# A change to a kernel

A Trainium2 kernel in raw Bass. Each change is traced through the code before it is run; then its result is given, and at the end why.

## The inputs

The reference program's inputs, by name, type and shape:

~~~text
x: float32 [50000, 128]
src: int32 [25000]
dst: int32 [25000]
edge_attr_32: float32 [25000, 32]
L0_gnn_W1: float32 [128, 256]
L0_gnn_b1: float32 [256]
L0_gnn_Wf1: float32 [256, 256]
L0_gnn_bf1: float32 [256]
L0_gnn_Wf2: float32 [256, 256]
L0_gnn_bf2: float32 [256]
L0_gnn_W2: float32 [256, 128]
L0_gnn_b2: float32 [128]
L1_gnn_Wq: float32 [128, 128]
L1_gnn_bq: float32 [128]
L1_gnn_Wk: float32 [128, 128]
L1_gnn_bk: float32 [128]
L1_gnn_Wv: float32 [128, 128]
L1_gnn_bv: float32 [128]
L1_gnn_We: float32 [32, 128]
L1_gnn_Wskip: float32 [128, 128]
L1_gnn_bskip: float32 [128]
L1_gnn_W1: float32 [128, 128]
L1_gnn_b1: float32 [128]
L1_gnn_W2: float32 [128, 128]
L1_gnn_b2: float32 [128]
~~~

## The kernel

This version passes the check below. Parts that the changes do not touch are left out, as marked.

~~~python
import concourse.bass as bass
from concourse import mybir
F32 = mybir.dt.float32
F32R = mybir.dt.float32r
F16 = mybir.dt.float16
I32 = mybir.dt.int32
ALU = mybir.AluOpType
ACT = mybir.ActivationFunctionType
AX = mybir.AxisListType
P = 128
NODES, EDGES = 50000, 25000
D, H2 = 128, 256
HEADS, HC, ED = 4, 32, 32
TE = -(-EDGES // P)
TL = -(-(-(-NODES // P) - TE) // 8) * 8
TN = TE + TL
SLOTS, NPAD = TE * P, TN * P
# ... lines 18 to 23 left out
def skewed(eng, count, steps, ring=4, unrolled=False):
    most = max(lag for lag, _ in steps)
    head = -(-(most + ring) // ring) * ring
    turns = (count - head) // ring
    def turn(t, residue):
        for lag, body in steps:
            j = t - lag
            if not isinstance(j, int) or 0 <= j < count:
                body(j, (residue - lag) % ring)
    if unrolled or turns < 1:
        for t in range(count + most):
            turn(t, t % ring)
        return
    for t in range(head):
        turn(t, t % ring)
    end = head + ring * turns
    with eng.Fori(head, end - ring + 1, ring) as i:
        for c in range(ring):
            turn(i + c, c)
    for t in range(end, count + most):
        turn(t, t % ring)
# ... lines 45 to 52 left out
class Counts:
    def __init__(self):
        self.total = {}
    def phase(self, count, rates, ring=4):
        return Phase(self, count, rates, ring)
class Phase:
    def __init__(self, counts, count, rates, ring):
        self.counts, self.count, self.ring = counts, count, ring
        self.rate = {name: n for name, n in rates.items() if n}
        self.base = dict(counts.total)
# ... lines 63 to 69 left out
    def at(self, name, j, n=None):
        rate = self.rate[name]
        return j * rate + (self.base.get(name, 0) + (rate if n is None else n))
# ... lines 73 to 75 left out
    def end(self, name):
# ... lines 77 to 81 left out
def staggered(eng, blocks, size, early, steps, unrolled=False):
    def there(b, q):
        return not isinstance(b, int) or (0 <= b < blocks if early[q] else 0 < b <= blocks)
    def turn(b, odd, q):
# ... lines 86 to 94 left out
    end = 4 if unrolled else 4 + (blocks - 4) // 2 * 2
# ... lines 96 to 105 left out
class StaggerPhase:
    def __init__(self, counts, blocks, early, rates):
        self.base, self.rates, self.blocks, self.early = dict(counts.total), rates, blocks, early
        for name, r in rates.items():
            counts.total[name] = counts.total.get(name, 0) + blocks * sum(r)
    def at(self, name, b, q, n=None):
        r = self.rates[name]
        own = r[q] if n is None else n
        late = sum(x for x, e in zip(r, self.early) if not e)
        if isinstance(b, int) and b == 0:
            return self.base.get(name, 0) + sum(x for x, e in zip(r[:q], self.early) if e) + own
        if isinstance(b, int) and b == self.blocks:
            before = sum(x for x, e in zip(r[:q], self.early) if not e)
        else:
            before = sum(r[:q])
        return b * sum(r) + (self.base.get(name, 0) - late + before + own)
# ... lines 122 to 134 left out
    def end(self, name):
        return self.base.get(name, 0) + self.blocks * sum(self.rates[name])
def gnn_kernel(nc, a, out):
    tensors = {}
    def sb(name, shape, dt=F32):
        return nc.alloc_sbuf_tensor(name, list(shape), dt)
    def dram(name, shape, dt=F32):
        return nc.dram_tensor(name, list(shape), dt, kind="Internal").ap()
# ... lines 143 to 146 left out
    S = Sems()
    counts = Counts()
    pos_tab = dram("pos_tab", [NPAD, 2], I32)
    own_tab = dram("own_tab", [NPAD + LATE * P, 2], I32)
    xl_tab = dram("xl_tab", [NPAD, D])
    sum_tab = dram("sum_tab", [TE, P, P])
    deg_tab = dram("deg_tab", [3, SLOTS])
    z_tab = [dram(f"z{i}_tab", [NPAD, H2]) for i in range(4)]
    t_tab = [dram(f"t{i}_tab", [NPAD, H2]) for i in range(4)]
# ... lines 156 to 161 stand in the diff
    ident = sb("ident", [P, P])
    lead = sb("lead", [P, TE])
    carry = sb("carry", [P, TE])
# ... lines 165 to 171 stand in the diff
        tensors[name + "_w"] = sb(name + "_w", [P, ks, width])
    for name, width in (("b1", H2), ("bf1", H2), ("bf2", H2), ("b2", D)):
        tensors[name] = sb(name, [P, width])
    bf2_rows = sb("bf2_rows", [P, H2], F32R)
    psum = [nc.alloc_psum_tensor(f"bank{i}", [P, 512], F32) for i in range(8)]
    from contextlib import ExitStack
    m = dict(locals(), **tensors)
    with ExitStack() as passing:
        def early(name, shape, dt=F32):
            m[name] = passing.enter_context(nc.sbuf_tensor(name, list(shape), dt))
        early("own_key", [P, TE], I32)
# ... lines 183 to 190 stand in the diff
        early("ones_r", [P, P], F32R)
        early("bf2_parts", [P, H2], F32R)
        prepare(nc, a, S, counts, m)
        local_pass(nc, a, S, counts, m)
    with nc.sbuf_tensor("sums_all", [P, TE, P], F32) as sums_all:
        m["sums_all"] = sums_all
        coupled_stages(nc, a, S, counts, m)
        attention(nc, a, S, counts, m)
    return m
def prepare(nc, a, S, counts, m):
    ident, lead, carry, psum = m["ident"], m["lead"], m["carry"], m["psum"]
    from contextlib import ExitStack
    ctx = ExitStack()
# ... lines 204 to 210 stand in the diff
        next_f = sb("next_f", [P, TE])
        dst_hi = sb("dst_hi", [P, TE])
        dst_lo = sb("dst_lo", [P, TE])
# ... lines 214 to 220 left out
        odd_i = sb("odd_i", [P, TN], I32)
        odd_f = sb("odd_f", [P, TN])
        row_f = sb("row_f", [P, TN])
        ones = sb("ones", [P, P])
# ... lines 225 to 257 left out
        pos_rows = sb("pos_rows", [Q, 4, P, 2], I32)
        own_rows = sb("own_rows", [Q, 4, P, 2], I32)
        late_rows = sb("late_rows", [Q, 2, P, 2], I32)
        hot_deg, hot_tile, hot_part = psum[0], psum[1], psum[2]
        turns = TE // 4
        ph = counts.phase(turns, {"hot": 4, "hot_lead": 4, "counted": 4}, ring=2)
        NV = [0]
        with nc.Block() as block:
            @block.sync
            def _(sp):
# ... lines 268 to 275 stand in the diff
                               allow_small_or_imprecise_dtypes=True).then_inc(S["masks"], 1)
                nc.gpsimd.iota(pair_of[:].rearrange("p (j i) -> p j i", i=2), [[1, TE // 2], [0, 2]], base=0,
                               channel_multiplier=0, allow_small_or_imprecise_dtypes=True)
                nc.gpsimd.iota(row_of[:].rearrange("p (j i) -> p j i", i=2), [[0, TE // 2], [1, 2]], base=0,
                               channel_multiplier=2, allow_small_or_imprecise_dtypes=True)
# ... lines 281 to 296 stand in the diff
                for k in range(4):
                    last = nc.gpsimd.iota(own_rows[:, k, :, 1], [[1, P]], base=k * Q * P, channel_multiplier=P)
                last.then_inc(S["masks"], 1)
            @block.vector
            def _(dve):
                def link(ins):
                    NV[0] += 1
# ... lines 304 to 310 stand in the diff
                link(v.tensor_copy(next_f[:], next_i[:]))
                v.tensor_tensor(lead[:], dst_f[:], next_f[:], ALU.not_equal)
                link(v.tensor_copy(dst_hi[:], part_i[:]))
                v.tensor_copy(cols_h[:], cols[:])
                link(v.tensor_scalar(part_i[:], dst_i[:], P - 1, None, ALU.bitwise_and))
                v.tensor_copy(dst_lo[:], part_i[:])
                v.tensor_tensor(lead_tile[:], lead[:], pair_of[:], ALU.mult)
                v.tensor_tensor(lead_part[:], lead[:], row_of[:], ALU.mult)
                v.tensor_scalar(follow[:], lead[:], -1.0, 1.0, ALU.mult, ALU.add)
                link(v.memset(carry[:], 0.0))
                link(v.tensor_tensor(carry[:, 1:TE], dst_f[:, 1:TE], dst_f[:, 0:TE - 1], ALU.is_equal))
                cv = carry[:].rearrange("p (t i) -> p t i", i=2)
                link(v.tensor_scalar(cv[:, :, 0], cv[:, :, 0], ident[:, 0:1], None, ALU.mult))
                link(v.tensor_scalar(cv[:, :, 1], cv[:, :, 1], ident[:, P - 1:P], None, ALU.mult))
# ... lines 325 to 359 left out
        with nc.Block() as block:
            @block.vector
            def _(dve):
                v = nc.vector
                def link(ins):
                    NV[0] += 1
                    ins.then_inc(S["linked"], 1)
                    dve.wait_ge(S["linked"], NV[0])
                v.tensor_scalar(alone[:], hot_deg[:, 0:TN], 0.0, None, ALU.is_equal).then_inc(S["ranks"], 1)
# ... lines 369 to 434 left out
            def _(act):
# ... lines 436 to 438 left out
                nc.scalar.activation(found_turned[:, 0, :], psum[4][0:Q, :], ACT.Copy).then_inc(S["root"], 1)
# ... lines 440 to 445 left out
            def _(pool):
                g = nc.gpsimd
                n = [0]
                def link(ins):
                    n[0] += 1
                    ins.then_inc(S["keys_linked"], 1)
# ... lines 452 to 473 left out
            def _(pe):
# ... lines 475 to 481 left out
                def turned(bank, k, source, name):
                    nc.tensor.transpose(bank[0:Q, k * P:(k + 1) * P], source, ident[:]).then_inc(S[name], 1)
# ... lines 484 to 496 left out
                for n, bank in enumerate((psum[4], psum[0])):
                    for k in range(4):
                        pe.wait_ge(S["ranks"], 6 + 2 * k + 1 + n)
                        turned(bank, k, found[:, n, k * Q:(k + 1) * Q], "pos_turned")
# ... lines 501 to 508 left out
                for k in range(2):
                    turned(psum[1], k, late[:, k * Q:(k + 1) * Q], "pos_turned")
                pe.wait_ge(S["keys_linked"], 13)
                for k in range(4):
                    turned(psum[5], k, node_dinv[:, k * Q:(k + 1) * Q], "pos_turned")
# ... lines 514 to 526 stand in the diff
    def at(index):
        return bass.IndirectOffsetOnAxis(ap=index, axis=0)
    def find_own(t):
        pool.indirect_dma_start(out=three[:, t, 1:3], out_offset=None, in_=m["own_tab"],
                                in_offset=at(key[:, t:t + 1])).then_inc(S[f"own_found{t % 4}"], 16)
    for t in range(3):
        find_own(t)
        yield
    for t in range(TE):
        if t + 3 < TE:
            find_own(t + 3)
            yield
        pool.wait_ge(S[f"own_found{t % 4}"], 16 * (t // 4 + 1))
        pool.indirect_dma_start(out=m["pos_tab"], in_=three[:, t, 0:2], in_offset=None, out_offset=at(three[:, t, 2:3])
                                ).then_inc(S["placed"], 16)
        yield
# ... lines 543 to 545 left out
        pool.indirect_dma_start(out=xo[:, n % 4, t % 2, :], out_offset=None, in_=a["x"], in_offset=at(three[:, t, 2:3])
                                ).then_inc(S[f"xo_in{n % 4}"], 16)
        yield
    g.tensor_copy(m["dinv"][:], three[:, :, 1].bitcast(F32))
    g.tensor_copy(m["node_of"][:, 0:TE], three[:, :, 2])
    pool.wait_ge(S["placed"], 16 * TE)
    for t in range(TE):
# ... lines 553 to 559 stand in the diff
    with nc.sbuf_tensor("b_rest", [P, H2], F32) as b_rest, nc.sbuf_tensor("not_one", [P, 1], F32) as not_one:
        with nc.Block() as block:
            @block.sync
            def _(sp):
                for n, (name, ks, width, key) in enumerate(parts):
# ... lines 565 to 571 left out
            def _(act):
# ... lines 573 to 577 left out
                nc.scalar.activation(m["bf2_parts"][:], m["bf2"][:], ACT.Copy).then_inc(S["b_hi"], 1)
# ... lines 579 to 583 left out
                nc.vector.tensor_scalar(not_one[:], m["ident"][:, 1:2], -1.0, 1.0, ALU.mult, ALU.add)
# ... lines 585 to 592 left out
                nc.vector.tensor_scalar(b_rest[:], b_rest[:], m["ident"][:, 1:2], None, ALU.mult
                                        ).then_inc(S["b_split"], 1)
# ... lines 595 to 601 left out
    n, last = 0, None
# ... lines 603 to 607 left out
        last = nc.tensor.matmul(out, bias[0][:], bias[1][:], start=False, stop=True)
# ... lines 609 to 611 left out
        last = nc.tensor.matmul(out, x(k), w[:, k, :], start=(k == 0), stop=(k == ks - 1 and not bias))
    if bias:
        last = nc.tensor.matmul(out, bias[0], bias[1], start=False, stop=True)
    return last
def local_pass(nc, a, S, counts, m):
    from contextlib import ExitStack
    ctx = ExitStack()
    def sb(name, shape, dt=F32):
        return ctx.enter_context(nc.sbuf_tensor(name, list(shape), dt))
    G, C = 4, 10
    R = 2 * G
    Q = G * C
    blocks = TL // (2 * G)
    kind = ["first"] + ["mid", "end"] * 4 + ["last"]
    early = [q % 2 == 0 for q in range(Q)]
    layer = [q // R + (0 if q % 2 == 0 else C // 2) for q in range(Q)]
    group = [q % R // 2 for q in range(Q)]
    psum, ident = m["psum"], m["ident"]
    v = nc.vector
    split_weights(nc, a, S, m)
    with ctx:
# ... lines 633 to 646 left out
        rows_f = rows_i[:].bitcast(F32)
        built = sb("lbuilt", [P, 2, 2, P])
# ... lines 649 to 673 left out
        ph = StaggerPhase(counts, blocks, early, rates)
        turns_of = [len(range(odd, blocks, 2)) for odd in range(2)]
        base = dict(counts.total)
# ... lines 677 to 705 left out
        with nc.Block() as block:
            @block.gpsimd
            def _(pool):
                tables = edge_tables(nc, a, S, m, pool, xo)
                def gather_x(b, q, odd):
# ... lines 711 to 717 left out
                    for i in range(2):
                        t = (b * G + group[q]) * 2 + i
                        pool.indirect_dma_start(
                            out=x_in[:, h, i, :], out_offset=None, in_=a["x"],
                            in_offset=bass.IndirectOffsetOnAxis(ap=m["local_node"][:, t:t + 1], axis=0)
                        ).then_inc(S[f"gathered{h}"], 16)
# ... lines 724 to 745 left out
            def _(sp):
                def keep(b, q, odd):
# ... lines 748 to 750 left out
                    sp.wait_ge(S[f"gathered{h}"], landed(f"gathered{h}", b, odd, 2, 2))
# ... lines 752 to 763 left out
                def store(b, q, odd):
# ... lines 765 to 787 left out
                def store_sums(b, q, odd):
# ... lines 789 to 792 left out
                    sp.dma_start(m["sum_tab"][n * 2:(n + 1) * 2, :, :].rearrange("t p f -> p t f"),
                                 built[:, n % 2, :, :]).then_inc(S[f"s_out{n % 2}"], 16)
                staggered(sp, blocks, Q, early,
                          [(0, load_rows), (3, load_again), (5, keep), (16, store), (17, store_own), (18, store_sums)],
                          unrolled=True)
# ... lines 798 to 801 left out
                for odd in range(2):
                    for g in range(G):
                        h = odd * G + g
                        sp.wait_ge(S[f"stored{h}"], counts.total[f"stored{h}"])
                        sp.wait_ge(S[f"stored_too{h}"], counts.total[f"stored_too{h}"])
            @block.tensor
            def _(pe):
                def turn(b, q, odd):
                    c, h = layer[q], odd * G + group[q]
                    if c == 0:
                        pe.wait_ge(S[f"gathered{h}"], landed(f"gathered{h}", block_of(b, q), odd, 2, 2))
# ... lines 813 to 822 left out
                    last.then_inc(S["turned"], 1)
                def multiply(b, q, odd):
# ... lines 825 to 841 left out
            def _(act):
                def high(b, q, odd):
                    n = H2 if layer[q] == 0 else 2 * H2
                    k = bank(b, q)
                    act.wait_ge(S["turned"], ph.at("turned", b, q))
# ... lines 847 to 849 left out
                    nc.scalar.activation(x_hi[:, k].rearrange("p k n -> p (k n)")[:, 0:n], psum[k][:, 0:n],
                                         ACT.Copy).then_inc(S["high"], 1)
# ... lines 852 to 864 left out
                def scale(b, q, odd):
# ... lines 866 to 869 left out
                    for i in range(2):
                        last = nc.scalar.activation(target[c][:, h, i, :], target[c][:, h, i, :], ACT.Copy,
                                                    scale=inv[:, h, i:i + 1])
# ... lines 873 to 884 left out
            def _(dve):
# ... lines 886 to 921 left out
                def take(b, q, odd):
# ... lines 923 to 958 left out
                def build(b, q, odd):
# ... lines 960 to 965 left out
                    if k == 0:
                        dve.wait_ge(S[f"s_rows{s}"], b * 32 + 16 * (n // 2 + 1))
                        v.tensor_copy(rows_f[:, s, :], rows_i[:, s, :]).then_inc(S["s_built"], 1)
                        return
                    if k == 2:
                        dve.wait_ge(S["s_built"], b * 8 + 2 * n + 1)
# ... lines 972 to 980 stand in the diff
def coupled_stages(nc, a, S, counts, m):
    from contextlib import ExitStack
    ctx = ExitStack()
    def sb(name, shape, dt=F32):
        t = ctx.enter_context(nc.sbuf_tensor(name, list(shape), dt))
        m[name] = t
        return t
# ... lines 988 to 1017 left out
def coupled_stage(nc, S, counts, m, kind, r, source, target, others):
    first, mid, end, final = (kind == k for k in ("first", "mid", "end", "last"))
    normed = first or mid
    rooted = normed or final
    pairs = TE // 2
# ... lines 1023 to 1026 left out
    v, psum, ident = nc.vector, m["psum"], m["ident"]
    own, rows, sums, y, u, rest = (m[n] for n in ("c_own", "c_rows", "sums_all", "y", "c_u", "c_rest"))
# ... lines 1029 to 1038 left out
    ph = counts.phase(pairs, {
        "gathered*": 32, "own_in*": 16, "sums_in*": 16 if first else 0, "degs_in*": 16 if by_pe else 0,
        "rest_begun": 1 if begun else 0, "others_in*": 16 * len(others), "scaled": 2 if first else 0, "carried": 2, "summed": 2,
        "own_scaled": 1 if first else 0, "u_set": 1, "turned": 1, "copied": 1,
        "product": 1, "taken": 1, "rest_set": n_rest, "squared": 1 if normed else 0,
        "chain": 2 if final else 0, "clamped": 1 if rooted else 0,
# ... lines 1045 to 1056 left out
    with nc.Block() as block:
        @block.sync
        def _(sp):
            def load(j, s):
                if past(j, 4):
                    sp.wait_ge(S["u_set"], ph.at("u_set", j - 4))
                if first:
# ... lines 1064 to 1066 left out
                    sp.dma_start(runs(own[:, s, :, :], D), tiles(m["xo_tab"], j, D)).then_inc(S[f"own_in{s}"], 16)
                else:
                    sp.dma_start(runs(own[:, s, :, :], H2), tiles(source, j, H2)).then_inc(S[f"own_in{s}"], 16)
# ... lines 1070 to 1083 left out
            if turned_degs:
                sp.wait_ge(S["degs_split"], 2)
                for n, part in enumerate((deg_hi, deg_hi, deg_lo)):
                    for k, tiles_ in enumerate((P, TE - P)):
# ... lines 1088 to 1091 left out
        def _(pool):
            def gather(j, s):
                if past(j, 4):
                    pool_wait(pool, S["summed"], ph.at("summed", j - 4), S["apart"])
                for i in range(2):
                    t = j * 2 + i
                    pool.indirect_dma_start(
                        out=rows[:, s, i, 0:win], out_offset=None, in_=source,
# ... lines 1100 to 1110 stand in the diff
                                        ).then_inc(S["inverted"], 1)
# ... lines 1112 to 1122 stand in the diff
                if rooted and j >= 8:
                    invert(j - 8, j % 4)
        @block.tensor
        def _(pe):
            def add_up(i):
                def step(j, s):
# ... lines 1129 to 1134 left out
                    nc.tensor.matmul(psum[s % 2][:, i * win:(i + 1) * win],
                                     sums[:, j * 2 + i, :],
                                     rows[:, s, i, 0:win], start=True, stop=True).then_inc(S["summed"], 1)
                return step
            def turn(j, s):
                pe.wait_ge(S["u_set"], ph.at("u_set", j))
                if past(j, 2):
                    pe.wait_ge(S["copied"], ph.at("copied", j - 2))
# ... lines 1143 to 1146 left out
                last.then_inc(S["turned"], 1)
            def multiply(i):
                def step(j, s):
                    if i == 0:
                        pe.wait_ge(S["copied"], ph.at("copied", j))
# ... lines 1152 to 1166 left out
            skewed(pe, pairs, [(0, add_up(0)), (2, turn), (3, multiply(0)), (0, add_up(1)), (3, multiply(1))],
                   unrolled=True)
        @block.scalar
        def _(act):
            n = ks * H2
            def copy(j, s):
                act.wait_ge(S["turned"], ph.at("turned", j))
                if past(j, 2):
                    act.wait_ge(S["product"], ph.at("product", j - 2))
                nc.scalar.activation(xt[:, s % 2].rearrange("p k n -> p (k n)")[:, 0:n], psum[2 + s % 2][:, 0:n],
                                     ACT.Copy).then_inc(S["copied"], 1)
            def scale_own(j, s):
                act.wait_ge(S[f"own_in{s}"], ph.ring_at("own_in", j, s))
                if past(j, 2):
                    act.wait_ge(S["turned"], ph.at("turned", j - 2))
                for i in range(2):
                    last = nc.scalar.activation(u[:, s % 2, i, 0:D], own[:, s, i, 0:D], ACT.Copy,
                                                scale=dinv[:, bass.ds(j * 2 + i, 1)])
# ... lines 1185 to 1191 left out
            def scale(j, s):
# ... lines 1193 to 1196 left out
            def square(j, s):
# ... lines 1198 to 1202 left out
                for i in range(2):
                    last = nc.scalar.activation(m["c_squares"][:, i, :], y[:, s, i, :], ACT.Square,
                                                scale=m["c_root_deg"][:, bass.ds(j * 2 + i, 1)],
                                                accum_out=ss[:, s, i:i + 1])
                last.then_inc(S["squared"], 1)
            def begin_rest(j, s):
# ... lines 1209 to 1211 left out
                nc.scalar.activation(rest[:, s % 2, :, :], zs[len(others) - 1][:, s, :, :], ACT.Copy,
                                     scale=1.5 if r == 0 else -1 / 3).then_inc(S["rest_begun"], 1)
            def store(j, s):
# ... lines 1215 to 1237 left out
        def _(dve):
# ... lines 1239 to 1252 left out
            def carry_on(i):
                p0 = (0, 96)[i]
                def step(j, s):
                    if i == 0:
                        dve.wait_ge(S[f"gathered{s}"], ph.ring_at("gathered", j, s))
# ... lines 1258 to 1278 left out
            def add_own(j, s):
                dve.wait_ge(S["summed"], ph.at("summed", j))
                dve.wait_ge(S[f"own_in{s}"], ph.ring_at("own_in", j, s))
                if past(j, 2):
                    dve.wait_ge(S["turned"], ph.at("turned", j - 2))
# ... lines 1284 to 1291 left out
            def add_rest(j, s):
                dve.wait_ge(S[f"others_in{s}"], ph.ring_at("others_in", j, s))
                count = [0]
                def rest_step(ins):
                    count[0] += 1
                    ins.then_inc(S["rest_set"], 1)
# ... lines 1298 to 1320 left out
            def take(j, s):
# ... lines 1322 to 1376 left out
def attention(nc, a, S, counts, m):
    from contextlib import ExitStack
    ctx = ExitStack()
    def sb(name, shape, dt=F32):
        t = ctx.enter_context(nc.sbuf_tensor(name, list(shape), dt))
        m[name] = t
        return t
    with ctx:
# ... lines 1385 to 1393 left out
        scores(nc, a, S, counts, m)
        shares_and_finish(nc, a, S, counts, m)
def scores(nc, a, S, counts, m):
    from contextlib import ExitStack
    ctx = ExitStack()
    def sb(name, shape, dt=F32):
# ... lines 1400 to 1412 stand in the diff
        w_edge = sb("a_w_edge", [K, 3 * D])
        w_edge_most = sb("a_w_edge_most", [K, 3 * D])
        w_edge_hi = sb("a_w_edge_hi", [K, 3 * D], F32R)
# ... lines 1416 to 1427 left out
        with nc.Block() as block:
            @block.sync
            def _(sp):
                for n, key in enumerate(("Wk", "Wv", "Wq")):
# ... lines 1432 to 1437 left out
                for n, key in enumerate(("bk", "bv", "bq")):
                    sp.dma_start(w_edge[3 * ED:K, n * D:(n + 1) * D], a["L1_gnn_" + key].partition_broadcast(2)
                                 ).then_inc(S["a_weights"], 16)
                for name, key in (("w_skip", "Wskip"), ("w_up", "W1"), ("w_down", "W2")):
# ... lines 1442 to 1450 stand in the diff
                def store(j, s):
                    sp.wait_ge(S["values"], ph.at("values", j))
                    sp.dma_start(pair_rows(m["v_tab"], j), run(values[:, s, :, :])).then_inc(S[f"stored{s}"], 16)
                skewed(sp, pairs, [(0, load), (5, store)])
                for s in range(4):
                    sp.wait_ge(S[f"stored{s}"], ph.ring_end("stored", s))
                sp.wait_ge(S["a_weights"], 288)
            @block.gpsimd
            def _(pool):
                nc.gpsimd.memset(m["neg_half"][:], -0.5).then_inc(S["a_constants"], 1)
                def gather(j, s):
# ... lines 1462 to 1475 stand in the diff
            def _(pe):
                pe.wait_ge(S["a_split"], 5)
                def turn(j, s):
# ... lines 1479 to 1486 stand in the diff
                    pe.wait_ge(S["edge_low"], ph.at("edge_low", j))
                    if past(j, 2):
                        pe.wait_ge(S["values"], ph.at("values", j - 2))
                        pe.wait_ge(S["weighed"], ph.at("weighed", j - 2))
                    for i in range(2):
# ... lines 1492 to 1496 left out
                                             start=False, stop=False)
                        for n, (x, w) in enumerate(((x_hi, w_hi), (x_hi, w_lo), (x_lo, w_hi))):
# ... lines 1499 to 1505 stand in the diff
                    act.wait_ge(S["turned"], ph.at("turned", j))
                    if past(j, 2):
                        act.wait_ge(S["product"], ph.at("product", j - 2))
# ... lines 1509 to 1514 stand in the diff
                def take(j, s):
                    act.wait_ge(S["product"], ph.at("product", j))
                    if past(j, 4):
                        act.wait_ge(S[f"stored{s}"], ph.ring_at("stored", j, s, back=1))
                    for i in range(2):
                        last = nc.scalar.activation(values[:, s, i, :], psum[2 + 2 * (s % 2) + i][:, D:2 * D], ACT.Copy)
                    last.then_inc(S["values"], 1)
                    if past(j, 2):
                        act.wait_ge(S["weighed"], ph.at("weighed", j - 2))
                    for i in range(2):
# ... lines 1525 to 1534 stand in the diff
                v.tensor_reduce(is_rest[:], ident[:, 2 * ED:3 * ED], AX.X, ALU.add).then_inc(S["a_split"], 1)
# ... lines 1536 to 1541 stand in the diff
                                    ident[3 * ED:K, :].unsqueeze(1).to_broadcast([2, 2, P]), 0.0, 1.0,
                                    ALU.mult, ALU.add)
                dve.wait_ge(S["a_weights"], 288)
                dve.wait_ge(S["a_high"], 2)
                dve.wait_ge(S["a_split"], 3)
                v.tensor_tensor(w_lo[:], m["w_kvq"][:], w_hi[:].bitcast(F32), ALU.subtract)
                v.tensor_tensor(w_edge_lo[:], w_edge[:], w_edge_hi[:].bitcast(F32), ALU.subtract)
                v.tensor_scalar(w_edge_most[:], w_edge_hi[:].bitcast(F32), not_rest[0:K, :], None, ALU.mult
                                ).then_inc(S["a_split"], 1)
                dve.wait_ge(S["a_split"], 4)
                v.scalar_tensor_tensor(w_edge_parts[:], w_edge_lo[:], is_rest[0:K, :], w_edge_most[:], ALU.mult, ALU.add
                                       ).then_inc(S["a_split"], 1)
                def low(j, s):
                    dve.wait_ge(S["copied"], ph.at("copied", j))
                    v.tensor_tensor(x_lo[:, s % 2, :], psum[s % 2][:], x_hi[:, s % 2, :].bitcast(F32), ALU.subtract
                                    ).then_inc(S["low"], 1)
                def edge_low(j, s):
                    dve.wait_ge(S["edge_high"], ph.at("edge_high", j))
# ... lines 1560 to 1578 left out
        for start, which, body in steps:
# ... lines 1580 to 1587 left out
def shares_and_finish(nc, a, S, counts, m):
    from contextlib import ExitStack
    ctx = ExitStack()
    def sb(name, shape, dt=F32):
        return ctx.enter_context(nc.sbuf_tensor(name, list(shape), dt))
    far, pairs, half = TL // 2, TE // 2, TE // 2
# ... lines 1594 to 1609 left out
    v, psum, ident = nc.vector, m["psum"], m["ident"]
# ... lines 1611 to 1614 left out
    ph = counts.phase(pairs, {"own_in*": 16, "weighed": 1, "carried": 2, "summed": 2,
                              "den": 3, "shared": 1})
# ... lines 1617 to 1622 left out
    with ctx:
# ... lines 1624 to 1626 left out
        ends = sb("r_ends", [P, w])
# ... lines 1628 to 1631 left out
        row = sb("r_row", [2, P])
# ... lines 1633 to 1638 left out
        rows = sb("w_rows", [P, 4, 2, wide])
# ... lines 1640 to 1645 left out
        up = sb("fl_up", [P, 2, 2 * P])
        down = sb("fl_down", [P, 2, 2 * P])
# ... lines 1648 to 1653 left out
        with nc.Block() as block:
            @block.sync
            def _(sp):
# ... lines 1657 to 1669 left out
                def row_move(d):
                    def step(_):
                        sp.wait_ge(S["r_ready"], 2 + 3 * d)
                        for n in range(2):
                            sp.dma_start(row0[0:1, n, 0:P], row[n:n + 1, :]).then_inc(S["r_moved"], 16)
# ... lines 1675 to 1682 left out
                def load(j):
# ... lines 1684 to 1686 left out
                    sp.dma_start(run(v_in[:, s, :, :]), pair_rows(m["v_tab"], j)
                                 ).then_inc(S[f"own_in{s}"], 16)
                def far_load(j):
                    s = j % 4
                    if j >= 4:
                        sp.wait_ge(S["turned"], fp.at("turned", j - 4))
                    sp.dma_start(run(x_in[:, s, :, :]), pair_rows(m["x1_tab"], order[j])).then_inc(S[f"far_in{s}"], 16)
# ... lines 1694 to 1703 left out
            def _(pool):
# ... lines 1705 to 1715 left out
                def scatter(j):
                    pool.wait_ge(S["done"], fp.at("done", j))
                    for i in range(2):
                        t = 2 * order[j] + i
                        pool.indirect_dma_start(
                            out=m["out"], in_=y[:, j % 4, i, :], in_offset=None,
                            out_offset=bass.IndirectOffsetOnAxis(ap=m["node_of"][:, t:t + 1], axis=0),
                            bounds_check=NODES - 1, oob_is_err=False).then_inc(S[f"scattered{j % 4}"], 16)
# ... lines 1724 to 1727 left out
            def _(pe):
# ... lines 1729 to 1734 left out
                def pair_turn(d):
                    def step(_):
                        pe.wait_ge(S["r_ready"], 1 + 3 * d)
                        nc.tensor.transpose(psum[0][0:2, 0:P], pair[:], ident[:]).then_inc(S["r_turned"], 1)
                    return step
                def side_turn(d):
                    def step(_):
                        pe.wait_ge(S["r_ready"], 3 + 3 * d)
                        nc.tensor.transpose(psum[1][:, 0:1], row0[0:1, 2, 0:P], ident[0:1, 0:1]).then_inc(S["r_turned"], 1)
# ... lines 1744 to 1753 left out
                def add_up(i):
                    def step(j):
# ... lines 1756 to 1760 left out
                        nc.tensor.matmul(psum[s % 2][:, i * wide:(i + 1) * wide], m["sums_all"][:, j * 2 + i, :],
                                         rows[:, s, i, :], start=True, stop=True).then_inc(S["summed"], 1)
                    return step
                def turn(j):
                    s = j % 4
                    pe.wait_ge(S[f"far_in{s}"], fp.ring_at("far_in", j, s))
                    if j >= 1:
                        pe.wait_ge(S["copied"], fp.at("copied", j - 1))
# ... lines 1769 to 1771 left out
                    last.then_inc(S["turned"], 1)
                def skip_(j):
                    pe.wait_ge(S["copied"], fp.at("copied", j))
# ... lines 1775 to 1785 left out
                def up_(j):
# ... lines 1787 to 1789 left out
                    nc.tensor.matmul(psum[4][:, 0:2 * P], m["w_up"][:], skip[:, j % 4, :], start=True, stop=True
                                     ).then_inc(S["up"], 1)
                def down_(j):
# ... lines 1793 to 1795 left out
                    nc.tensor.matmul(psum[5][:, 0:2 * P], m["w_down"][:], up[:, j % 2, :], start=True, stop=True
                                     ).then_inc(S["down"], 1)
# ... lines 1798 to 1810 left out
            def _(act):
# ... lines 1812 to 1819 left out
                def copy(j):
# ... lines 1821 to 1846 left out
            def _(dve):
# ... lines 1848 to 1996 left out
                def scale(j):
# ... lines 1998 to 2009 left out
def kernel(**inputs):
# ... lines 2011 to 2018 left out
    src, dst = np.asarray(inputs["src"]), np.asarray(inputs["dst"])
# ... lines 2020 to 2040 left out
~~~

## The check

Each version is built for the chip and then run in the instruction-level simulator with its race detector on. The run must end, and the outputs must be finite and agree with the reference within bounds. A version can fail by a data race, a semaphore race, a deadlock, NaN or inf, wrong values, a read of memory that it has not written, or a refusal by the build. The simulator fills memory that was never written with NaN and refuses most reads of bytes that still belong to an earlier tile. The race detector takes semaphore waits and drains, with what follows from them, as order. Queue order serves between TensorE's matmuls and transposes, except in the row-tile case below; on another engine it does not order a compute instruction's write after an earlier compute instruction's read, whatever the distance. It also counts as data races, when nothing orders them, two engines on one PSUM bank and 32-partition quadrant, reads included; two matmuls from different row tiles of one tiling mode into one bank and quadrant; and two Pool instructions in which different Q7 cores both read or both write the same 16 partitions, the cores being counted from each operand's start partition. A wait on an engine's compute instruction covers its earlier compute instructions. Most reads of SBUF or PSUM bytes last written under another tensor's name are refused, padding included.

## Change 1, to the kernel above

~~~diff
--- before.py
+++ after.py
@@ -156,6 +156,7 @@
     xf_tab = dram("xf_tab", [NPAD, H2])
     x1_tab = dram("x1_tab", [NPAD, D])
     v_tab = dram("v_tab", [SLOTS, D])
+    last_tab = dram("last_tab", [TE // 2, 2, D])
     alpha_line = dram("alpha_line", [HEADS, SLOTS])
     max_line = dram("max_line", [HEADS, SLOTS])
     xo_tab = dram("xo_tab", [SLOTS, D])
@@ -165,7 +166,8 @@
     src_i = sb("src_i", [P, TE], I32)
     dst_i = sb("dst_i", [P, TE], I32)
     src_pair = sb("src_pair", [P, TE, 2], I32)
-    dst_pair = sb("dst_pair", [P, TE, 2], I32)
+    last_dst = sb("last_dst", [P, 2], I32)
+    last_pos = sb("last_pos", [P, 2, 2], I32)
     dinv = sb("dinv", [P, TE])
     node_of = sb("node_of", [P, TN], I32)
     for name, ks, width in (("w1", 1, H2), ("wf1", 2, H2), ("wf2", 2, H2), ("w2", 2, D)):
@@ -183,8 +185,6 @@
         early("own_three", [P, TE, 3], I32)
         early("local_node", [P, TL], I32)
         early("dst_f", [P, TE])
-        early("up", [P, P])
-        early("down", [P, P])
         for name, ks, width in (("w1", 1, H2), ("wf1", 2, H2), ("wf2", 2, H2), ("w2", 2, D)):
             early(name + "_hi", [P, ks, width], F32R)
             early(name + "_lo", [P, ks, width], F32R)
@@ -204,7 +204,7 @@
     def sb(name, shape, dt=F32):
         return ctx.enter_context(nc.sbuf_tensor(name, list(shape), dt))
     with ctx:
-        src_i, dst_i, dst_f, up, down, own_three = (m[n] for n in ("src_i", "dst_i", "dst_f", "up", "down", "own_three"))
+        src_i, dst_i, dst_f, own_three = (m[n] for n in ("src_i", "dst_i", "dst_f", "own_three"))
         Q = QUARTER
         next_i = sb("next_i", [P, TE], I32)
         part_i = sb("part_i", [P, TE], I32)
@@ -268,8 +268,14 @@
                 sp.dma_start(dst_i[:], a["dst"]).then_inc(S["edges_in"], 16)
                 sp.dma_start(next_i[:], a["dst_next"]).then_inc(S["edges_in"], 16)
                 sp.dma_start(src_i[:], a["src"]).then_inc(S["edges_in"], 16)
+                sp.wait_ge(S["filled"], 1)
+                for i, row in enumerate((P - 1, 0)):
+                    sp.dma_start(m["last_dst"][0:TE // 2, i:i + 1],
+                                 a["dst"][row:row + 1, :].rearrange("o (j i) -> i j o", i=2)[i]
+                                 ).then_inc(S["edges_in"], 16)
             @block.gpsimd
             def _(pool):
+                nc.gpsimd.memset(m["last_dst"][:], 0).then_inc(S["filled"], 1)
                 nc.gpsimd.memset(ones[:], 1.0).then_inc(S["filled"], 1)
                 nc.gpsimd.memset(ident[:], 0.0).then_inc(S["filled"], 1)
                 nc.gpsimd.iota(cols[:], [[1, TN]], base=0, channel_multiplier=0,
@@ -281,16 +287,12 @@
                 nc.gpsimd.iota(part[:], [[0, 1]], base=0, channel_multiplier=1,
                                allow_small_or_imprecise_dtypes=True).then_inc(S["masks"], 1)
                 nc.gpsimd.memset(zeros[:], 0.0).then_inc(S["masks"], 1)
-                pool.wait_ge(S["filled"], 2)
+                pool.wait_ge(S["filled"], 3)
                 nc.gpsimd.affine_select(ident[:], ident[:], [[-1, P]], ALU.not_equal, 1.0, base=0,
-                                        channel_multiplier=1).then_inc(S["masks"], 1)
-                nc.gpsimd.affine_select(up[:], ones[:], [[1, P]], ALU.is_ge, 0.0, base=0,
-                                        channel_multiplier=-1).then_inc(S["masks"], 1)
-                nc.gpsimd.affine_select(down[:], ones[:], [[-1, P]], ALU.is_ge, 0.0, base=0,
                                         channel_multiplier=1).then_inc(S["masks"], 1)
                 nc.gpsimd.affine_select(above[:], ones[:], [[1, P]], ALU.is_ge, 0.0, base=-1,
                                         channel_multiplier=-1).then_inc(S["masks"], 1)
-                nc.gpsimd.memset(m["dst_pair"][:], 0)
+                nc.gpsimd.memset(m["last_pos"][:], 0)
                 nc.gpsimd.memset(late_rows[:, :, :, 0].bitcast(F32), 1.0)
                 nc.gpsimd.iota(own_three[:, :, 0].rearrange("p (j i) -> p j i", i=2), [[2 * P, TE // 2], [1, 2]], base=0,
                                channel_multiplier=2)
@@ -304,7 +306,7 @@
                     ins.then_inc(S["linked"], 1)
                     dve.wait_ge(S["linked"], NV[0])
                 dve.wait_ge(S["edges_in"], 48)
-                dve.wait_ge(S["masks"], 7)
+                dve.wait_ge(S["masks"], 5)
                 v = nc.vector
                 v.tensor_copy(dst_f[:], dst_i[:])
                 v.tensor_scalar(part_i[:], dst_i[:], 7, None, ALU.logical_shift_right)
@@ -514,13 +516,13 @@
             @block.sync
             def _(sp):
                 sp.wait_ge(S["rows_set"], 3)
-                sp.wait_ge(S["masks"], 8)
+                sp.wait_ge(S["masks"], 6)
                 for table, rows in ((m["pos_tab"], pos_rows), (m["own_tab"][0:NPAD, :], own_rows)):
                     sp.dma_start(table.rearrange("(k h l) o -> h k (l o)", k=4, h=Q),
                                  rows[:].rearrange("h k l o -> h k (l o)")).then_inc(S["edges_in"], 16)
                 sp.dma_start(m["own_tab"][NPAD:NPAD + LATE * P, :].rearrange("(k h l) o -> h k (l o)", k=2, h=Q),
                              late_rows[:].rearrange("h k l o -> h k (l o)")).then_inc(S["edges_in"], 16)
-                sp.wait_ge(S["edges_in"], 96)
+                sp.wait_ge(S["edges_in"], 128)
 def edge_tables(nc, a, S, m, pool, xo):
     g = nc.gpsimd
     key, three = m["own_key"], m["own_three"]
@@ -553,7 +555,12 @@
         pool.indirect_dma_start(out=m["src_pair"][:, t, :], out_offset=None, in_=m["pos_tab"],
                                 in_offset=at(m["src_i"][:, t:t + 1])).then_inc(S["placed"], 16)
         yield
-    pool.wait_ge(S["placed"], 32 * TE)
+    for i in range(2):
+        pool.indirect_dma_start(out=m["last_pos"][:, i, :], out_offset=None, in_=m["pos_tab"],
+                                in_offset=at(m["last_dst"][:, i:i + 1]), bounds_check=NPAD - 1, oob_is_err=False
+                                ).then_inc(S["placed"], 16)
+        yield
+    pool.wait_ge(S["placed"], 32 * TE + 32)
 def split_weights(nc, a, S, m):
     parts = [("w1", 1, H2, "L0_gnn_W1"), ("wf1", 2, H2, "L0_gnn_Wf1"), ("wf2", 2, H2, "L0_gnn_Wf2"),
              ("w2", 2, D, "L0_gnn_W2")]
@@ -972,9 +979,8 @@
                         if not isinstance(b, int) or 4 * b + n >= 2:
                             dve.wait_ge(S[f"s_out{s}"], b * 32 + 16 * (n // 2))
                     i = k // 2 - 1
-                    ins = v.scalar_tensor_tensor(built[:, s, i, :], rows_f[:, s, i * P:(i + 1) * P],
-                                                 m["dst_f"][:, bass.ds(b * 8 + (n * 2 + i), 1)],
-                                                 m[("up", "down")[i % 2]][:], ALU.is_equal, ALU.mult)
+                    ins = v.tensor_scalar(built[:, s, i, :], rows_f[:, s, i * P:(i + 1) * P],
+                                          m["dst_f"][:, bass.ds(b * 8 + (n * 2 + i), 1)], None, ALU.is_equal)
                     if k == 4:
                         ins.then_inc(S["s_built"], 1)
                 staggered(dve, blocks, Q, early, [(6, normalise), (1, low), (3, add_rest), (3, take), (0, build)])
@@ -1100,11 +1106,6 @@
                         in_offset=bass.IndirectOffsetOnAxis(ap=m["src_i"][:, t:t + 1] if first
                                                               else m["src_pair"][:, t, 0:1], axis=0)
                     ).then_inc(S[f"gathered{s}"], 16)
-                for t in found_here.get(j, ()):
-                    pool.indirect_dma_start(
-                        out=m["dst_pair"][:, t, :], out_offset=None, in_=m["pos_tab"],
-                        in_offset=bass.IndirectOffsetOnAxis(ap=m["dst_i"][:, t:t + 1], axis=0),
-                        bounds_check=NPAD - 1, oob_is_err=False).then_inc(S["dst_found"], 16)
             def invert(j, s):
                 pool_wait(pool, S["clamped"], ph.at("clamped", j), S["apart"])
                 nc.gpsimd.tensor_tensor(inv[:, s, :], ss[:, s, :], m["c_neg_half"][:], ALU.pow
@@ -1112,11 +1113,6 @@
             if first:
                 nc.gpsimd.memset(m["c_neg_half"][:], -0.5).then_inc(S["c_constants"], 1)
                 pool.wait_ge(S["c_constants"], 1)
-            found_here = {}
-            if end and r in (1, 2):
-                found_here = {j: [(r - 1) * (pairs // 2) + j // 2] for j in range(1, pairs, 2)}
-            elif end and r == 3:
-                found_here = {j: [pairs + j] for j in range(pairs)}
             for j in range(pairs + (8 if rooted else 0)):
                 if j < pairs:
                     gather(j, j % 4)
@@ -1400,13 +1396,16 @@
         return ctx.enter_context(nc.sbuf_tensor(name, list(shape), dt))
     pairs = TE // 2
     v, psum, ident = nc.vector, m["psum"], m["ident"]
-    ph = counts.phase(pairs, {"gathered*": 64, "own_in*": 48, "turned": 1, "copied": 1,
+    ph = counts.phase(pairs, {"gathered*": 32, "own_in*": 112, "turned": 1, "copied": 1,
                               "product": 1, "query": 1, "values": 1, "weighed": 1, "alpha": 1, "stored*": 16,
                               "low": 1, "edge_high": 1, "edge_low": 1})
     def past(j, n):
         return not isinstance(j, int) or j >= n
     with ctx:
-        rows = sb("a_rows", [P, 4, 4, D])
+        rows = sb("a_rows", [P, 4, 2, D])
+        ends = sb("a_ends", [P, 4, 2, D])
+        last_rows = sb("a_last_rows", [P, 2, D])
+        told = sb("a_told", [P, TE])
         K = 3 * ED + 2
         edge = sb("a_edge", [3 * ED, 4, 2 * P])
         edge_parts = sb("a_edge_parts", [K, 4, 2 * P], F32R)
@@ -1442,9 +1441,20 @@
                     sp.dma_start(m[name][:], a["L1_gnn_" + key]).then_inc(S["a_weights"], 16)
                 for name, key in (("b_skip", "bskip"), ("b_up", "b1"), ("b_down", "b2")):
                     sp.dma_start(m[name][:], a["L1_gnn_" + key].unsqueeze(1)).then_inc(S["a_weights"], 16)
+                sp.wait_ge(S["last_found"], 32)
+                sp.dma_start(m["last_tab"], last_rows[0:pairs, :, :]).then_inc(S["last_out"], 16)
+                sp.wait_ge(S["last_out"], 16)
                 def load(j, s):
                     if past(j, 4):
                         sp.wait_ge(S["edge_low"], ph.at("edge_low", j - 4))
+                        sp.wait_ge(S["turned"], ph.at("turned", j - 4))
+                    own = m["x1_tab"].rearrange("(j p i) c -> i p j c", p=P, i=2)
+                    for i, (rows_, row) in enumerate(((slice(0, P - 1), P - 1), (slice(1, P), 0))):
+                        sp.dma_start(ends[rows_, s, i:i + 1, :], own[i][rows_, bass.ds(j, 1), :]
+                                     ).then_inc(S[f"own_in{s}"], 16)
+                        sp.dma_start(ends[row:row + 1, s, i:i + 1, :],
+                                     m["last_tab"].rearrange("j i c -> i j c")[i:i + 1, bass.ds(j, 1), :]
+                                     ).then_inc(S[f"own_in{s}"], 16)
                     for part in range(3):
                         sp.dma_start(edge[part * ED:(part + 1) * ED, s, :],
                                      a["edge_attr"][0:ED, bass.ds(j * (2 * P), 2 * P)]).then_inc(S[f"own_in{s}"], 16)
@@ -1462,14 +1472,17 @@
                     if past(j, 4):
                         pool_wait(pool, S["turned"], ph.at("turned", j - 4), S["apart"])
                         pool_wait(pool, S[f"gathered{s}"], ph.ring_at("gathered", j, s, back=1), S["apart"])
-                    for n, which in enumerate((m["src_pair"], m["dst_pair"])):
-                        for i in range(2):
-                            t = j * 2 + i
-                            pool.indirect_dma_start(
-                                out=rows[:, s, n * 2 + i, :], out_offset=None, in_=m["x1_tab"],
-                                in_offset=bass.IndirectOffsetOnAxis(ap=which[:, t, 0:1], axis=0)
-                            ).then_inc(S[f"gathered{s}"], 16)
-                pool.wait_ge(S["dst_found"], 16 * TE)
+                    for i in range(2):
+                        t = j * 2 + i
+                        pool.indirect_dma_start(
+                            out=rows[:, s, i, :], out_offset=None, in_=m["x1_tab"],
+                            in_offset=bass.IndirectOffsetOnAxis(ap=m["src_pair"][:, t, 0:1], axis=0)
+                        ).then_inc(S[f"gathered{s}"], 16)
+                for i in range(2):
+                    pool.indirect_dma_start(
+                        out=last_rows[:, i, :], out_offset=None, in_=m["x1_tab"],
+                        in_offset=bass.IndirectOffsetOnAxis(ap=m["last_pos"][:, i, 0:1], axis=0)
+                    ).then_inc(S["last_found"], 16)
                 for j in range(pairs):
                     gather(j, j % 4)
             @block.tensor
@@ -1479,8 +1492,12 @@
                     pe.wait_ge(S[f"gathered{s}"], ph.ring_at("gathered", j, s))
                     if past(j, 2):
                         pe.wait_ge(S["low"], ph.at("low", j - 2))
-                    for i in range(4):
-                        last = nc.tensor.transpose(psum[s % 2][:, i * P:(i + 1) * P], rows[:, s, i, :], ident[:])
+                    for i in range(2):
+                        nc.tensor.transpose(psum[s % 2][:, i * P:(i + 1) * P], rows[:, s, i, :], ident[:])
+                    pe.wait_ge(S["edge_high"], ph.at("edge_high", j))
+                    for i in range(2):
+                        last = nc.tensor.matmul(psum[s % 2][:, (2 + i) * P:(3 + i) * P], ends[:, s, i, :],
+                                                m["sums_all"][:, j * 2 + i, :], start=True, stop=True)
                     last.then_inc(S["turned"], 1)
                 def multiply(j, s):
                     pe.wait_ge(S["low"], ph.at("low", j))
@@ -1499,7 +1516,7 @@
                             last = nc.tensor.matmul(bank[:, 2 * D:3 * D], x[:, s % 2, (2 + i) * P:(3 + i) * P],
                                                     w[:, 2 * D:3 * D], start=False, stop=(n == 2))
                     last.then_inc(S["product"], 1)
-                skewed(pe, pairs, [(0, turn), (1, multiply)])
+                skewed(pe, pairs, [(0, turn), (1, multiply)], unrolled=True)
             @block.scalar
             def _(act):
                 def copy(j, s):
@@ -1509,6 +1526,9 @@
                     nc.scalar.activation(x_hi[:, s % 2, :], psum[s % 2][:], ACT.Copy).then_inc(S["copied"], 1)
                 def edge_high(j, s):
                     act.wait_ge(S[f"own_in{s}"], ph.ring_at("own_in", j, s))
+                    for i in range(2):
+                        nc.scalar.activation(ends[:, s, i, :], ends[:, s, i, :], ACT.Copy,
+                                             scale=told[:, bass.ds(j * 2 + i, 1)])
                     if past(j, 4):
                         act.wait_ge(S["product"], ph.at("product", j - 4))
                     nc.scalar.activation(edge_parts[0:3 * ED, s, :], edge[:, s, :], ACT.Copy).then_inc(S["edge_high"], 1)
@@ -1525,10 +1545,11 @@
                         last = nc.scalar.activation(query[:, s % 2, i, :], psum[2 + 2 * (s % 2) + i][:, 2 * D:3 * D],
                                                     ACT.Copy, scale=HC ** -0.5)
                     last.then_inc(S["query"], 1)
+                act.wait_ge(S["a_split"], 3)
                 act.wait_ge(S["a_weights"], 288)
                 nc.scalar.activation(w_hi[:], m["w_kvq"][:], ACT.Copy).then_inc(S["a_high"], 1)
                 nc.scalar.activation(w_edge_hi[:], w_edge[:], ACT.Copy).then_inc(S["a_high"], 1)
-                skewed(act, pairs, [(0, edge_high), (0, copy), (1, take)])
+                skewed(act, pairs, [(0, edge_high), (1, copy), (2, take)])
             @block.vector
             def _(dve):
                 v.memset(w_edge[0:3 * ED, 2 * D:3 * D], 0.0).then_inc(S["a_zeros"], 1)
@@ -1536,6 +1557,10 @@
                 dve.wait_ge(S["a_split"], 1)
                 v.tensor_tensor(is_rest[:], is_rest[:], ident[:, K - 1:K], ALU.add).then_inc(S["a_split"], 1)
                 dve.wait_ge(S["a_split"], 2)
+                for i, row in enumerate((P - 1, 0)):
+                    v.tensor_scalar(told[:].rearrange("p (j i) -> p j i", i=2)[:, :, i],
+                                    m["lead"][:].rearrange("p (j i) -> p j i", i=2)[:, :, i],
+                                    ident[:, row:row + 1], None, ALU.max)
                 v.tensor_scalar(not_rest[:], is_rest[:], -1.0, 1.0, ALU.mult, ALU.add).then_inc(S["a_split"], 1)
                 for s in range(4):
                     v.tensor_scalar(edge_parts[3 * ED:K, s, :].rearrange("p (i c) -> p i c", c=P),
~~~

### Trace

1. The hunks in order.
   - h1: new DRAM `last_tab` [98, 2, 128].
   - h2: `dst_pair` goes; `last_dst` [P,2] and `last_pos` [P,2,2] arrive.
   - h3, h4: `up` and `down` go.
   - h5: SP waits `filled` 1, then issues two more DMAs on `edges_in`; Pool memsets `last_dst`, incrementing `filled`.
   - h6: Pool waits `filled` 3, two selects go, and `last_pos` is cleared.
   - h7, h8: `masks` waits 7 to 5 and 8 to 6; `edges_in` 96 to 128.
   - h9: two gathers into `last_pos`, `placed` +32.
   - h10: `built` becomes a plain equality.
   - h11, h12: the `dst_pair` gathers go.
   - h13: `gathered*` 64 to 32, `own_in*` 48 to 112; `rows` halves; `ends`, `last_rows`, `told` arrive.
   - h14: SP writes `last_tab` and loads `ends`.
   - h15: Pool gathers two source tiles per pair, plus `last_rows`.
   - h16, h17: PE makes two transposes and two matmuls with `sums_all`; its schedule is unrolled.
   - h18, h19: ACT scales `ends`, waits `a_split` 3, and shifts its lags.
   - h20: DVE computes `told`.

2. Sizes. TE = 196, 98 pairs; TL = 200, TN = 396. `last_dst[0:98, i:i+1]` takes [98,1] from row 127 or row 0 of `a["dst"]`, columns 2j+i. The rearranged source indexed by `[i]` is [98,1]. The shapes agree.

3. Is the clear of `last_dst` ordered before those DMAs? The first Pool increment of `filled` belongs to `memset(m["last_dst"][:], 0)`, and SP has `sp.wait_ge(S["filled"], 1)`. Later `filled` increments come from later instructions of the same strict-FIFO queue. Partitions 98 to 127 keep index 0, which is valid. This closes.

4. `edges_in` in the first block. SP issues dst (+16), next (+16), src (+16), then after `filled` >= 1 the two column loads (+16 each). The total is 80. The old 96 was 48 plus three table stores, so the new 128 is 48+32+48, consistent with no other increments. The vector block still has `dve.wait_ge(S["edges_in"], 48)`.
   Can other increments meet 48? `filled` reaches 1 from a Pool memset that waits for none of the DMAs. SP has no `edges_in` wait between the third load and the fourth. All five can be in flight together. If next and both small loads complete, the semaphore stands at 48 while dst and src are outstanding. Partial engine counts can also mix to 48.

5. Does the SP queue order them? The Trainium skill's DMA page states that completion is not FIFO per issuing engine, and that DMAs in flight on one semaphore can fill each other's count. So no order follows from issue. The first uses after the wait are `v.tensor_copy(dst_f[:], dst_i[:])` and the shift of `dst_i`; later comes `link(v.tensor_copy(next_f[:], next_i[:]))`. The wait no longer proves that either buffer has landed. The next DVE wait, `masks` 5, concerns Pool only. Before the change the three loads were the only increments possible until the later stores, so 48 meant all three. The suspicion stands: the 48 is ambiguous among 80.

6. Final wait on `edges_in`: 80+48 = 128, exact. `masks`: the two removed selects each incremented it and the later ones shift by two, so 7 becomes 5 (through `above`) and 8 becomes 6 (the last iota). These close.

7. `placed`: 16·196 is waited, then 196 source gathers and two more give 32·196+32 = 6304. The wait matches. `last_pos` is cleared in `prepare`, blocks earlier; its gathers follow `placed` 16·TE, so `pos_tab` is complete. This closes.

8. `built`: `tensor_scalar` with `is_equal` and a [P,1] fp32 pointer scalar is a legal operand form. Both triangles are now kept, so row 127 of an even tile and row 0 of an odd tile still hold their whole in-tile sum, as do leads (last of a run in even tiles, first in odd ones). Non-leads get the run's sum instead of a prefix. How every non-lead row is used lies in lines left out.

9. `own_in*`: per pair, two DMAs for each `i` give 4, and three edge parts give 7, so 112. `gathered*`: 2·16 = 32. For j = 0, `ends[0:127, s, 0]` comes from `x1_tab` and row 127 from `last_tab`; `ends[1:128, s, 1]` and row 0 likewise. All partitions are written. `own[i]` after the rearrange is [p, j, c], and its slice fits [127,1,128].

10. `last_rows`: Pool issues two gathers adding `last_found` 32; SP waits 32, writes rows 0 to 97 to `last_tab`, and waits `last_out` 16 before `load`. SP blocks only on Pool gathers that need nothing from SP in this block, so no cycle appears.

11. `ends` reuse: ACT scales in place after `own_in`, and the following activation carries `edge_high`, which covers it. PE waits `edge_high` j before the matmuls, and SP waits `turned` j-4 before reloading the slot. For j = 4, slot 0 waits for turn 0. `told` is written before the `not_rest` instruction carrying `a_split` 3, which ACT awaits. These close.

12. PE and ACT progress. `turn` j needs `edge_high` j, which needs `product` j-4, and `copy` j needs `turned` j. In ACT's turn t the order is `edge_high` t, `copy` t-1, `take` t-2. PE runs turn t, multiply t-1. For t = 4, `edge_high` 4 needs `product` 0, made in PE turn 1 after `copy` 0 in ACT turn 1. No cycle. PSUM columns 256 to 511 of bank s%2 are written by matmuls of the same full-array tile as the transposes, and nothing accumulates.

13. Space: `dst_pair` frees 1568 bytes per partition and the masks 1024 earlier. In `scores`, `rows` shrinks by 4096 while `ends` (4096), `last_rows` (1024) and `told` (784) are added. Growth is small.

14. Ranking. The first thing reached is the DVE wait for 48 on `edges_in`, with five unordered DMA completions feeding it. That ambiguity exists on every schedule, although a lucky arrival order would give right data. The same gap leaves the `dst_i` read unordered, but its root is the wait that different increments can meet. The later attention counts close. The forecast is a semaphore race reported in `prepare`.

Verdict before the run: it fails with a semaphore race (chance of passing: 10 in 100).

### Result

The version was refused by the build.

~~~text
ValueError: Your last dimension for in_dst ap.ap=[[2, 98]] isn't contiguous! This results in O(n) DMAs for 1 element each. Fix or silence with `dma_start(..., allow_slow_non_contiguous=True)` or `with nc.allow_non_contiguous_dma(reason=...)`, which add [1, 1] padding
  line 2063, in kernel: gnn_kernel(nc, a, out)
  line 193, in gnn_kernel: prepare(nc, a, S, counts, m)
  line 266, in prepare: @block.sync
  line 273, in _: sp.dma_start(m["last_dst"][0:TE // 2, i:i + 1],
~~~

## Trying a fix

The build refuses the source of the DMA at line 273: `in_dst ap.ap=[[2, 98]]` is 98 elements at a step of 2. `rearrange("o (j i) -> i j o", i=2)[i]` keeps one of every two columns of a `dst` row, and change 1 added it. Allowing it would silence the check. A repair can instead move contiguous runs: both columns of each pair go into a `last_dst` of [P, 2, 2], and the gather takes entry [i, i], so the same indices reach `last_pos`. The printed loads of `ends` and the store to `last_tab` end in contiguous runs of 128. Behind the refusal stands the fault of steps 4 and 5: the DVE wait for 48 on `edges_in` can be met by the small loads. SP can wait 48 before issuing them.

~~~diff
--- before.py
+++ after.py
@@ -167,5 +167,5 @@
     dst_i = sb("dst_i", [P, TE], I32)
     src_pair = sb("src_pair", [P, TE, 2], I32)
-    last_dst = sb("last_dst", [P, 2], I32)
+    last_dst = sb("last_dst", [P, 2, 2], I32)
     last_pos = sb("last_pos", [P, 2, 2], I32)
     dinv = sb("dinv", [P, TE])
@@ -269,8 +269,9 @@
                 sp.dma_start(next_i[:], a["dst_next"]).then_inc(S["edges_in"], 16)
                 sp.dma_start(src_i[:], a["src"]).then_inc(S["edges_in"], 16)
+                sp.wait_ge(S["edges_in"], 48)
                 sp.wait_ge(S["filled"], 1)
                 for i, row in enumerate((P - 1, 0)):
-                    sp.dma_start(m["last_dst"][0:TE // 2, i:i + 1],
-                                 a["dst"][row:row + 1, :].rearrange("o (j i) -> i j o", i=2)[i]
+                    sp.dma_start(m["last_dst"][0:TE // 2, i, :],
+                                 a["dst"][row:row + 1, :].rearrange("o (j i) -> o j i", i=2)[0]
                                  ).then_inc(S["edges_in"], 16)
             @block.gpsimd
@@ -558,5 +559,5 @@
     for i in range(2):
         pool.indirect_dma_start(out=m["last_pos"][:, i, :], out_offset=None, in_=m["pos_tab"],
-                                in_offset=at(m["last_dst"][:, i:i + 1]), bounds_check=NPAD - 1, oob_is_err=False
+                                in_offset=at(m["last_dst"][:, i, i:i + 1]), bounds_check=NPAD - 1, oob_is_err=False
                                 ).then_inc(S["placed"], 16)
         yield
~~~

Source and destination become [98, 2] with a last dimension of step 1, so the refusal goes. The small loads are issued only after all 48 counts have arrived, so they cannot meet the DVE wait; the total stays 128. `last_dst` grows by 8 bytes per partition. The risks left are later ones: the space total in `scores`, the left-out uses of the unmasked sums, and left-out waits on the shared semaphores. Chance of passing: 62 in 100.

The patched version passed the check.

The run confirms that the refusal is gone and that the counts close; the patched version was not run on a chip. The patch cures the fault for the check: each row now moves in unit steps, and the gathers still pick the same indices. Each small load still has 98 runs, one for each destination partition, now of two values instead of one, so the patch meets the rule on the last dimension without lowering the number of runs. It moves twice the values and gives up the overlap of the small loads with the three full ones. A semaphore of their own would keep that overlap. No run tested the added wait for 48 alone.

## Why change 1 failed

The refusal names its own rule: the last dimension of a DMA's access pattern has to be contiguous unless the call, or a `with nc.allow_non_contiguous_dma(...)` around it, allows otherwise. It guards against many small descriptors, not against wrong values. The Trainium skill's page on DMA bandwidth and descriptors gives the ground: a strided last dim lowers to one descriptor per element. Before the change, the three edge loads took whole tensors, and only they could feed `edges_in` before the wait for 48.

On a chip. The build refuses this version, so no program exists and nothing reaches a chip.

The trace in hindsight. Step 2 went wrong. It computed the source as [98,1] and closed with "The shapes agree", testing the shape but never the step. Writing the pattern as step and count would have shown the stride, with only a size-1 dimension after it. Neither form of permission that the message names is in the printed change.

Step 14 was wrong to call the `edges_in` wait for 48 the first thing reached and to forecast a race report, since a build refusal comes before any race report. The ambiguity itself follows from the code: five DMAs, 80 in total, with a wait for 48 among them, and the two small loads ordered neither after that wait nor after the increments it counts. No run shows it. The patched version does not have it, since SP waits for 48 before it issues the small loads. The remaining counts, 128, 6304, 112 and 32, recount correctly.

To carry over. When a change adds a DMA that picks every n-th element of a DRAM row through `rearrange`, write its pattern as [step, count] and check that the last dimension longer than 1 has step 1, or that the call or an enclosing `nc.allow_non_contiguous_dma` explicitly allows the strided form. Matching shapes do not show this.
